# SBUF-to-SBUF DMA duplication of the low-rank adapter rows (t and B) in the first phase, addressed through bitcast views of the float32r tensors

A Trainium2 kernel in raw Bass, reviewed for correctness before it was run.

## The reference

~~~python
import numpy as np
import jax
import jax.numpy as jnp
def _softmax(x, axis=-1):
    return jax.nn.softmax(x, axis=axis)
def _gelu(x):
    return jax.nn.gelu(x, approximate=True)
def _silu(x):
    return jax.nn.silu(x)
def _sigmoid(x):
    return jax.nn.sigmoid(x)
def _layernorm(x, axis=-1, eps=1e-05):
    m = jnp.mean(x, axis=axis, keepdims=True)
    v = jnp.var(x, axis=axis, keepdims=True)
    return (x - m) / jnp.sqrt(v + eps)
def _scatter_add(tgt, idx, src, axis=0):
    return tgt.at[idx].add(src)
def _segment_sum(src, seg, n):
    return jax.ops.segment_sum(src, seg, n)
kernel_name = 'mk_adaln_ffn_d2_seqx_r8_12a081'
def setup_inputs(seed: int=0):
    np.random.seed(seed)
    _w = jnp.asarray
    def _rec_inputs():
        import jax
        import jax.numpy as jnp
        _rk = jax.random.key(seed)
        x = 7.22e-05 + 1 * jax.random.normal(jax.random.fold_in(_rk, 1), (8, 128, 512), jnp.float32)
        _lenS = 128 - jax.random.randint(jax.random.fold_in(_rk, 7), (8,), 0, max(1, 128 // 4) + 1, jnp.int32)
        _lenS2 = 128 - jax.random.randint(jax.random.fold_in(_rk, 8), (8,), 0, max(1, 128 // 4) + 1, jnp.int32)
        itok_B_2_6 = jax.random.randint(jax.random.fold_in(_rk, 11), (8,), 2, 7, jnp.int32)
        itok_B_0_23 = jax.random.randint(jax.random.fold_in(_rk, 12), (8,), 0, 24, jnp.int32)
        return (x, itok_B_2_6, itok_B_0_23)
    x, itok_B_2_6, itok_B_0_23 = _rec_inputs()
    def _L0_cond_setup():
        import jax, jax.numpy as jnp
        import numpy as np
        B, N, H, F = (4, 64, 512, 1376)
        L, R, RANK = (1, 16, 16)
        SCALE = 0.5
        key = jax.random.key(seed)
        ks = jax.random.split(key, 12)
        nrm = lambda k, shape, fan: jax.random.normal(k, shape, jnp.float32) * fan ** (-0.5)
        inp = {'x': jax.random.normal(ks[0], (B, N, H), jnp.float32), 'W_gate': nrm(ks[1], (F, H), H), 'W_up': nrm(ks[2], (F, H), H), 'W_down': nrm(ks[3], (H, F), F), 'A_gate': nrm(ks[4], (L, R, RANK, H), H), 'B_gate': nrm(ks[5], (L, R, F, RANK), RANK), 'A_up': nrm(ks[6], (L, R, RANK, H), H), 'B_up': nrm(ks[7], (L, R, F, RANK), RANK), 'A_down': nrm(ks[8], (L, R, RANK, F), F), 'B_down': nrm(ks[9], (L, R, H, RANK), RANK), 'lora_indices': jax.random.randint(ks[10], (B,), 0, R), 'layer_idx': 0}
        return inp
    _L0_cond_all = _L0_cond_setup()
    _L0_cond_in = {k: v for k, v in _L0_cond_all.items() if k in ('W_gate', 'W_up', 'W_down', 'A_gate', 'B_gate', 'A_up', 'B_up', 'A_down', 'B_down')}
    del _L0_cond_all
    def _L0_ffn_setup():
        import jax, jax.numpy as jnp
        import numpy as np
        B, S, H, I, R = (4, 32, 512, 1792, 4)
        def _anemll_linear(x, w, su, sv):
            w_eff = w * (su @ sv)
            return jnp.einsum('bsh,oh->bso', x, w_eff)
        key = jax.random.key(seed)
        ks = jax.random.split(key, 10)
        sd = 0.02
        return {'x': jax.random.normal(ks[0], (B, S, H), dtype=jnp.float32), 'gate_w': jax.random.normal(ks[1], (I, H), dtype=jnp.float32) * sd, 'gate_su': jax.random.normal(ks[2], (I, R), dtype=jnp.float32) * 0.5, 'gate_sv': jax.random.normal(ks[3], (R, H), dtype=jnp.float32) * 0.5, 'up_w': jax.random.normal(ks[4], (I, H), dtype=jnp.float32) * sd, 'up_su': jax.random.normal(ks[5], (I, R), dtype=jnp.float32) * 0.5, 'up_sv': jax.random.normal(ks[6], (R, H), dtype=jnp.float32) * 0.5, 'down_w': jax.random.normal(ks[7], (H, I), dtype=jnp.float32) * sd, 'down_su': jax.random.normal(ks[8], (H, R), dtype=jnp.float32) * 0.5, 'down_sv': jax.random.normal(ks[9], (R, I), dtype=jnp.float32) * 0.5}
    _L0_ffn_all = _L0_ffn_setup()
    _L0_ffn_in = {k: v for k, v in _L0_ffn_all.items() if k in ('gate_w', 'gate_su', 'gate_sv', 'up_w', 'up_su', 'up_sv', 'down_w', 'down_su', 'down_sv')}
    del _L0_ffn_all
    def _L1_cond_setup():
        import jax, jax.numpy as jnp
        import numpy as np
        R = 16
        ALPHA = 32
        SCALING = ALPHA / R
        SLOTS = 32
        IN_F = 512
        OUT_F = 512
        B, T = (8, 128)
        key = jax.random.key(seed)
        k1, k2, k3, k4, k5, k6 = jax.random.split(key, 6)
        x = jax.random.normal(k1, (B, T, IN_F), dtype=jnp.float32)
        adapter_mapping = jax.random.randint(k2, (B,), 0, SLOTS, dtype=jnp.int32)
        W = jax.random.normal(k3, (OUT_F, IN_F), dtype=jnp.float32) * 0.02
        b = jax.random.normal(k4, (OUT_F,), dtype=jnp.float32) * 0.02
        lora_As = jax.random.normal(k5, (SLOTS, IN_F, R), dtype=jnp.float32) * 0.02
        lora_Bs = jax.random.normal(k6, (SLOTS, R, OUT_F), dtype=jnp.float32) * 0.02
        return {'x': x, 'adapter_mapping': adapter_mapping, 'W': W, 'b': b, 'lora_As': lora_As, 'lora_Bs': lora_Bs}
    _L1_cond_all = _L1_cond_setup()
    _L1_cond_in = {k: v for k, v in _L1_cond_all.items() if k in ('W', 'b', 'lora_As', 'lora_Bs')}
    del _L1_cond_all
    def _L1_ffn_setup():
        import jax, jax.numpy as jnp
        import numpy as np
        H = 512
        I = 1792
        G = 128
        def dequant(q, s, g=G):
            O, In = q.shape
            return (q.reshape(O, In // g, g).astype(s.dtype) * s[:, :, None]).reshape(O, In)
        key = jax.random.key(seed)
        ks = jax.random.split(key, 7)
        x = jax.random.normal(ks[0], (2, 256, H), dtype=jnp.float32)
        def mk_qlinear(kq, ksc, out_d, in_d):
            q = jax.random.randint(kq, (out_d, in_d), -8, 8, dtype=jnp.int32)
            s = jax.random.uniform(ksc, (out_d, in_d // G), dtype=jnp.float32, minval=0.005, maxval=0.02)
            return (q, s)
        gate_q, gate_s = mk_qlinear(ks[1], ks[2], I, H)
        up_q, up_s = mk_qlinear(ks[3], ks[4], I, H)
        down_q, down_s = mk_qlinear(ks[5], ks[6], H, I)
        return {'x': x, 'gate_q': gate_q, 'gate_s': gate_s, 'up_q': up_q, 'up_s': up_s, 'down_q': down_q, 'down_s': down_s}
    _L1_ffn_all = _L1_ffn_setup()
    _L1_ffn_in = {k: v for k, v in _L1_ffn_all.items() if k in ('gate_q', 'gate_s', 'up_q', 'up_s', 'down_q', 'down_s')}
    del _L1_ffn_all
    return {'x': x, 'itok_B_2_6': itok_B_2_6, 'itok_B_0_23': itok_B_0_23, 'L0_cond_W_gate': _L0_cond_in['W_gate'], 'L0_cond_W_up': _L0_cond_in['W_up'], 'L0_cond_W_down': _L0_cond_in['W_down'], 'L0_cond_A_gate': _L0_cond_in['A_gate'], 'L0_cond_B_gate': _L0_cond_in['B_gate'], 'L0_cond_A_up': _L0_cond_in['A_up'], 'L0_cond_B_up': _L0_cond_in['B_up'], 'L0_cond_A_down': _L0_cond_in['A_down'], 'L0_cond_B_down': _L0_cond_in['B_down'], 'L0_ffn_gate_w': _L0_ffn_in['gate_w'], 'L0_ffn_gate_su': _L0_ffn_in['gate_su'], 'L0_ffn_gate_sv': _L0_ffn_in['gate_sv'], 'L0_ffn_up_w': _L0_ffn_in['up_w'], 'L0_ffn_up_su': _L0_ffn_in['up_su'], 'L0_ffn_up_sv': _L0_ffn_in['up_sv'], 'L0_ffn_down_w': _L0_ffn_in['down_w'], 'L0_ffn_down_su': _L0_ffn_in['down_su'], 'L0_ffn_down_sv': _L0_ffn_in['down_sv'], 'L1_cond_W': _L1_cond_in['W'], 'L1_cond_b': _L1_cond_in['b'], 'L1_cond_lora_As': _L1_cond_in['lora_As'], 'L1_cond_lora_Bs': _L1_cond_in['lora_Bs'], 'L1_ffn_gate_q': _L1_ffn_in['gate_q'], 'L1_ffn_gate_s': _L1_ffn_in['gate_s'], 'L1_ffn_up_q': _L1_ffn_in['up_q'], 'L1_ffn_up_s': _L1_ffn_in['up_s'], 'L1_ffn_down_q': _L1_ffn_in['down_q'], 'L1_ffn_down_s': _L1_ffn_in['down_s']}
def reference(x, itok_B_2_6, itok_B_0_23, L0_cond_W_gate, L0_cond_W_up, L0_cond_W_down, L0_cond_A_gate, L0_cond_B_gate, L0_cond_A_up, L0_cond_B_up, L0_cond_A_down, L0_cond_B_down, L0_ffn_gate_w, L0_ffn_gate_su, L0_ffn_gate_sv, L0_ffn_up_w, L0_ffn_up_su, L0_ffn_up_sv, L0_ffn_down_w, L0_ffn_down_su, L0_ffn_down_sv, L1_cond_W, L1_cond_b, L1_cond_lora_As, L1_cond_lora_Bs, L1_ffn_gate_q, L1_ffn_gate_s, L1_ffn_up_q, L1_ffn_up_s, L1_ffn_down_q, L1_ffn_down_s):
    import jax
    import jax.numpy as jnp
    def _L0_cond_ref(x, W_gate, W_up, W_down, A_gate, B_gate, A_up, B_up, A_down, B_down, lora_indices, layer_idx):
        import jax, jax.numpy as jnp
        import numpy as np
        B, N, H, F = (4, 64, 512, 1376)
        L, R, RANK = (1, 16, 16)
        SCALE = 0.5
        def lora_add(base, inp, A, B):
            Ab = A[layer_idx][lora_indices]
            Bb = B[layer_idx][lora_indices]
            t = jnp.einsum('bri,bni->bnr', Ab, inp)
            return base + jnp.einsum('bor,bnr->bno', Bb, t) * SCALE
        gate = lora_add(jnp.einsum('bnh,fh->bnf', x, W_gate), x, A_gate, B_gate)
        up = lora_add(jnp.einsum('bnh,fh->bnf', x, W_up), x, A_up, B_up)
        act = jax.nn.silu(gate) * up
        down = lora_add(jnp.einsum('bnf,hf->bnh', act, W_down), act, A_down, B_down)
        return down
    def _L0_ffn_ref(x, gate_w, gate_su, gate_sv, up_w, up_su, up_sv, down_w, down_su, down_sv):
        import jax, jax.numpy as jnp
        import numpy as np
        B, S, H, I, R = (4, 32, 512, 1792, 4)
        def _anemll_linear(x, w, su, sv):
            w_eff = w * (su @ sv)
            return jnp.einsum('bsh,oh->bso', x, w_eff)
        a = _anemll_linear(x, gate_w, gate_su, gate_sv)
        b = _anemll_linear(x, up_w, up_su, up_sv)
        d = jax.nn.silu(a) * b
        return _anemll_linear(d, down_w, down_su, down_sv)
    def _L1_cond_ref(x, adapter_mapping, W, b, lora_As, lora_Bs):
        import jax, jax.numpy as jnp
        import numpy as np
        R = 16
        ALPHA = 32
        SCALING = ALPHA / R
        SLOTS = 32
        IN_F = 512
        OUT_F = 512
        B, T = (8, 128)
        base_out = jnp.einsum('bti,oi->bto', x, W) + b
        A = lora_As[adapter_mapping]
        Bm = lora_Bs[adapter_mapping]
        lora_h = jnp.einsum('bti,bir->btr', x, A)
        lora_out = jnp.einsum('btr,bro->bto', lora_h, Bm)
        return base_out + lora_out * SCALING
    def _L1_ffn_ref(x, gate_q, gate_s, up_q, up_s, down_q, down_s):
        import jax, jax.numpy as jnp
        import numpy as np
        H = 512
        I = 1792
        G = 128
        def dequant(q, s, g=G):
            O, In = q.shape
            return (q.reshape(O, In // g, g).astype(s.dtype) * s[:, :, None]).reshape(O, In)
        Wg = dequant(gate_q, gate_s)
        Wu = dequant(up_q, up_s)
        Wd = dequant(down_q, down_s)
        gate_score = jax.nn.silu(jnp.einsum('bsh,ih->bsi', x, Wg))
        intermediate = gate_score * jnp.einsum('bsh,ih->bsi', x, Wu)
        return jnp.einsum('bsi,hi->bsh', intermediate, Wd)
    x = x + _L0_ffn_ref(_L0_cond_ref(x, L0_cond_W_gate, L0_cond_W_up, L0_cond_W_down, L0_cond_A_gate, L0_cond_B_gate, L0_cond_A_up, L0_cond_B_up, L0_cond_A_down, L0_cond_B_down, itok_B_2_6, 0), L0_ffn_gate_w, L0_ffn_gate_su, L0_ffn_gate_sv, L0_ffn_up_w, L0_ffn_up_su, L0_ffn_up_sv, L0_ffn_down_w, L0_ffn_down_su, L0_ffn_down_sv)
    x = x + _L1_ffn_ref(_L1_cond_ref(x, itok_B_0_23, L1_cond_W, L1_cond_b, L1_cond_lora_As, L1_cond_lora_Bs), L1_ffn_gate_q, L1_ffn_gate_s, L1_ffn_up_q, L1_ffn_up_s, L1_ffn_down_q, L1_ffn_down_s)
    return x
_drawn_inputs = setup_inputs
def setup_inputs(seed=0):
    import zlib
    import numpy as np
    out = dict(_drawn_inputs(seed))
    spreads = {}
    factors = {}
    for name, (base, spread) in spreads.items():
        noise = np.random.default_rng([zlib.crc32(name.encode()), seed]).standard_normal(out[name].shape)
        drawn = base * np.exp(spread * noise) if base else spread * noise
        out[name] = jnp.asarray(drawn.astype(out[name].dtype))
    for name, factor in factors.items():
        out[name] = (out[name] * factor).astype(out[name].dtype)
    return out
~~~

## The kernel before

This version read memory that it had not written, or went out of bounds:

~~~text
RuntimeError: Attempt to read data for sbuf tensor t_bits_110 (id: 67) accessed memory that's potentially conflicting with
  - t_rows_109 (line 105, 
~~~

Parts that the change does not touch are left out, as marked.

~~~python
from collections import namedtuple
from contextlib import ExitStack
import concourse.bass as bass
from concourse import mybir
F32 = mybir.dt.float32
F32R = mybir.dt.float32r
I32 = mybir.dt.int32
ALU = mybir.AluOpType
ACT = mybir.ActivationFunctionType
P = 128
H = 512
HK = H // P
TOK = 1024
CT = 512
CH = TOK // CT
NB = 8
BC = NB // CH
R = 16
RB = BC * R
F0 = 1376
F1 = 1792
F0_TAIL = F0 - F0 // P * P
NKD = (F0 + P - 1) // P
SR = 4
WT = 1024
ACT_TILES = 7
NT1 = F1 // P
UQ = 2
KQ = 5
DQ_UP = (HK - UQ) * P
DQ_DOWN = (ACT_TILES - KQ) * P
GQ = HK + UQ
PACK = F1 + H
CUT = 6
BA = CUT * 2 * P
BB = 2 * F0 + H - BA
BP = 2 * P
NBP = NKD + H // BP
PAIRS = NB // 2
PT = TOK // PAIRS
PR = 2 * R
assert 4 * PR == P
WARM = 12
Phase = namedtuple("Phase", "name kind layer part tiles first t0 s0 g0 d0 m0 raw0 loads prep")
# ... lines 45 to 62 left out
        phases.append(Phase(name, kind, layer, part, tiles, first, t0, s0, g0, d0, m0, tuple(raw0), loads, prep))
        for j in range(tiles):
            raw0[(s0 + j) % 2] += 16 * loads
        t0 += tiles
        s0 += tiles
        if kind == "gate_up":
            g0 += CH * tiles
        else:
            d0 += CH * tiles
        if prep == "scale":
            m0 += tiles
    return phases
Group = namedtuple("Group", "n name k by m ea ev")
def plan_groups():
    gate_up = [("g", 0, "a"), ("g", 1, "v"), ("u", 0, "a"), ("g", 2, "v"), ("u", 1, "v"), ("u", 2, "a"), ("u", 3, "v"), ("g", 3, "v")]
    groups = []
    def add(n, name, k, by):
        last = groups[-1] if groups else None
        ea, ev = (last.ea, last.ev) if last else (0, 0)
        groups.append(Group(n, name, k, by, len(groups), ea + (by == "a"), ev + (by == "v")))
    for part in range(2):
        n = part * (ACT_TILES + HK)
        for j in range(ACT_TILES):
            for name, k, by in gate_up:
                add(n + j, name, k, by)
        n += ACT_TILES
        for o, ks in ((0, range(5)), (1, range(5)), (0, (5,)), (1, (5,)), (0, (6,)), (1, (6,)), (2, range(7)), (3, range(7))):
            for k in ks:
                if (part, o) == (1, HK - 1):
                    add(n + o, "l", k, "a" if k == 0 else "v")
                else:
                    add(n + o, "d", k, "a" if k in (0, 2) else "v")
    return groups
def adaln_ffn(nc, d, out):
    phases = plan_phases()
    following = dict(zip(phases, phases[1:]))
    groups = plan_groups()
    group_of = {(g.n, g.name, g.k): g for g in groups}
    named = {ph.name: ph for ph in phases}
    with ExitStack() as ctx:
        at = {}
        def place(name, shape, dt, offset):
            return nc.alloc_sbuf_tensor_at(name, shape, dt, offset=offset)
        def region(name, size):
            at[name] = at["top"]
            at["top"] += size
        def sem(name):
            return ctx.enter_context(nc.semaphore(name))
        KB = 1024
        at["top"] = (nc.sbuf_base + 63) // 64 * 64
        for name, size in (("h", 32 * KB), ("xp", 16 * KB), ("act_hi", ACT_TILES * 4 * KB), ("act_lo", ACT_TILES * 4 * KB),
                           ("w", 24 * KB), ("gated", 4 * KB), ("lora0", 11 * KB + BB * PAIRS * 4),
                           ("t", 8 * KB), ("t_hi", 4 * KB), ("mask", 2 * KB), ("pack", 4 * (F1 + 3 * H)), ("lora_b1", 8 * KB), ("small", 896)):
            region(name, size)
        h_hi = place("h_hi", [P, HK, TOK], F32R, at["h"])
        h_lo = place("h_lo", [P, HK, TOK], F32R, at["h"] + 16 * KB)
        xp = place("xp", [P, HK, TOK], F32, at["xp"])
        act_hi = place("act_hi", [P, ACT_TILES, TOK], F32R, at["act_hi"])
        act_lo = place("act_lo", [P, ACT_TILES, TOK], F32R, at["act_lo"])
        w_hi = place("w_hi", [P, 2, WT], F32R, at["w"])
        w_lo = place("w_lo", [P, 2, WT], F32R, at["w"] + 8 * KB)
        w_raw = place("w_raw", [P, 2, WT], F32, at["w"] + 16 * KB)
        gated = place("gated", [P, CH, CT], F32, at["gated"])
        warm = place("warm", [P, CT], F32R, at["gated"])
        a_dn = place("a_dn", [P, NKD, CH, 2 * RB], F32R, at["lora0"])
        b_rows = place("b_rows", [P, PAIRS, BB], F32R, at["lora0"] + 11 * KB)
        b_raw = place("b_raw", [P, PAIRS, BB], F32, at["lora0"] + 11 * KB)
        y_hi = place("y_hi", [P, HK, TOK], F32R, at["lora0"])
        y_lo = place("y_lo", [P, HK, TOK], F32R, at["lora0"] + 16 * KB)
        a1 = place("a1", [P, HK, CH, 2 * RB], F32R, at["lora0"] + 32 * KB)
        a1_raw = place("a1_raw", [P, NB, HK * R], F32, at["lora0"])
        b1_hi = place("b1_hi", [P, PAIRS, H], F32R, at["lora0"] + 4 * KB)
        b1_rows = place("b1_rows", [P, PAIRS, H], F32R, at["lora_b1"])
        b1_raw = place("b1_raw", [P, PAIRS, H], F32, at["lora_b1"])
        x_at = dict(zip((2, 6, 4, 3), range(at["h"], at["h"] + 32 * KB, 8 * KB)))
        x_at.update(zip((5, 1, 7), range(at["lora0"] + 11 * KB, at["lora0"] + 35 * KB, 8 * KB)))
        x_hi, x_lo = ({n: place(f"x{n}_{part}", [P, HK // 2, CT], F32R, x_at[n] + 4 * KB * at_half) for n in x_at}
                      for at_half, part in enumerate(("hi", "lo")))
        x_total = {n: place(f"x{n}_total", [P, HK // 2, CT], F32, x_at[n] + 4 * KB) for n in (6, 4, 3, 1, 7)}
        w7_hi, w7_lo = ([place(f"w7_{part}{s}", [P, 7 * 2 * P], F32R, place_of) for s, place_of in enumerate(places)]
                        for part, places in (("hi", (at["lora0"], at["w"])), ("lo", (at["lora_b1"], at["w"] + 7 * KB))))
        w_raw_first = place("w_raw_first", [P, WT], F32, x_at[7])
        w7_total = [place(f"w7_total{s}", [P, 7 * 2 * P], F32, place_of) for s, place_of in enumerate((at["lora_b1"], at["w"] + 7 * KB))]
        spare = [[at["gated"], at["gated"] + 2 * KB] + [at["t"] + 2 * KB * n for n in range(4)],
                 [at["t_hi"], at["t_hi"] + 2 * KB, at["lora0"] + 7 * KB, at["lora0"] + 9 * KB, at["lora0"] + 35 * KB, at["w"] + 14 * KB]]
        m2_copy, diff, part_sum, up0, gate0, gate1 = ([place(f"{name}_{s}", [P, CT], F32, spare[s][n]) for s in range(2)]
                                                      for n, name in enumerate(("m2_copy", "diff", "part_sum", "up0", "gate0", "gate1")))
        b_down = place("b_down", [P, PAIRS, H], F32R, at["act_hi"] + 20 * KB)
        t_hi = place("t_hi", [P, CH, CT], F32R, at["t_hi"])
        t_rows = place("t_rows", [P, 2, TOK], F32R, at["t"])
        t_bits = place("t_bits", [P, 2, TOK], F32, at["t"])
        gate_sum = place("gate_sum", [P, 4, TOK], F32, at["h"])
        up_sum = place("up_sum", [P, 3, TOK], F32, at["h"] + 16 * KB)
        up_more = place("up_more", [P, 2, TOK], F32, at["w"])
        last_q = place("last_q", [P, ACT_TILES * P], I32, at["act_hi"] + 24 * KB)
        last_f = place("last_f", [P, ACT_TILES * P], F32, at["act_hi"] + 20 * KB)
        s_wide = place("s_wide", [P, P * ACT_TILES], F32, at["lora0"] + 12 * KB)
        s_row = nc.dram_tensor("s_row", (1, P * ACT_TILES), F32, kind="Internal").ap()
        last_cut = 4 * P
        last_hi, last_lo = ([place(f"last_{part}{n}", [P, size], F32R, where) for n, (size, where) in
                             enumerate(zip((last_cut, ACT_TILES * P - last_cut), places))]
                            for part, places in (("hi", (at["w"] + 10 * KB, at["w"] + 14 * KB)), ("lo", (at["lora0"] + 36 * KB, at["mask"]))))
        down_sum = place("down_sum", [P, 3, TOK], F32, at["t"])
        down_more = [place(f"down_more{n}", [P, TOK], F32, x) for n, x in enumerate((at["lora_b1"], at["lora_b1"] + 4 * KB, at["h"] + 28 * KB))]
        w_int = place("w_int", [P, 2, WT], I32, at["w"] + 16 * KB)
        w_q = place("w_q", [P, 3, WT], F32R, at["pack"])
        seg_mask = place("seg_mask", [P, CT], F32, at["mask"])
        pack_long = place("pack_long", [P, F1], F32R, at["pack"])
        pack_short = place("pack_short", [P, 3, H], F32R, at["pack"] + 4 * F1)
        a_dn_raw = place("a_dn_raw", [P, NB, NKD * R], F32, at["xp"])
        pack_raw = place("pack_raw", [P, PACK], F32, at["xp"] + 4 * NB * NKD * R)
        a_gu_raw = place("a_gu_raw", [P, NB, HK * 2 * R], F32, at["act_hi"] + 20 * KB)
        a_gu_hi = place("a_gu_hi", [P, HK, CH, 2, BC, R], F32R, at["act_lo"] + 16 * KB)
        a_gu_lo = place("a_gu_lo", [P, HK, CH, 2, BC, R], F32R, at["act_lo"] + 20 * KB)
        b_hi = place("b_hi", [P, 2, PAIRS, BP], F32R, at["lora_b1"])
        short_hi = place("short_hi", [P, H], F32R, at["act_lo"] + 24 * KB)
        short_part = place("short_part", [P, H], F32, at["act_lo"] + 26 * KB)
        small = at["small"]
        ids0 = place("ids0", [1, NB], I32, small)
        ids1 = place("ids1", [1, NB], I32, small + 32)
        bias = place("bias", [P, HK], F32, small + 64)
        row_id = place("row_id", [P, 4], I32, small + 96)
        silu_first = place("silu_first", [P, 1], F32, small + 192)
        sel = place("sel", [P, 12], F32, small + 128)
        s_group = place("s_group", [P, NT1, HK + 2], F32, small + 192)
        s_up = place("s_up", [P, 2, NT1], F32, small + 544)
        s_down = place("s_down", [P, HK * NT1], F32, small + 672)
        assert small + 896 <= nc.sbuf_usable_end
        ps_gates, ps_ups, ps_downs = (ctx.enter_context(nc.psum_tensor(f"ps_{n}", [P, TOK], F32)) for n in ("gate", "up", "down"))
        ps_m = ctx.enter_context(nc.psum_tensor("ps_m", [P, WT], F32))
        ps_gate, ps_up, ps_down = ([ps[:, c * CT:(c + 1) * CT] for c in range(CH)] for ps in (ps_gates, ps_ups, ps_downs))
        group_banks = [ps_gates, ps_m, ps_downs, ps_ups]
        seven_banks = [(ps_up[0], ps_gate[1], ps_gate[0]), (ps_down[1], ps_down[0], ps_up[1])]
        raw_in, first_raw_in = [sem(f"raw_in{s}") for s in range(2)], sem("first_raw_in")
        warm_zero = sem("warm_zero")
        w_first_in = [sem(f"w_first_in{g}") for g in range(2)]
        x_in = [[sem(f"x_in{c}{k}") for k in range(HK)] for c in range(CH)]
        start_hi, start_lo = sem("start_hi"), sem("start_lo")
        x_again = sem("x_again")
        ids_in = [sem(f"ids_in{layer}") for layer in range(2)]
        bias_in, s_in = sem("bias_in"), sem("s_in")
        a_gu_in, b_in = ([sem(f"{n}{c}") for c in range(CH)] for n in ("a_gu_in", "b_in"))
        a_dn_in, b_again_in = sem("a_dn_in"), sem("b_again_in")
        a1_in, b1_in = sem("a1_in"), sem("b1_in")
        pack_zero, pack_in = sem("pack_zero"), sem("pack_in")
        mask_step, mask_ready = sem("mask_step"), sem("mask_ready")
        rows_ready = sem("rows_ready")
        sel_step = sem("sel_step")
        a_gu_hi_done, a_gu_ready = sem("a_gu_hi_done"), sem("a_gu_ready")
        a_dn_hi_done, a_dn_ready = sem("a_dn_hi_done"), sem("a_dn_ready")
        b_hi_done, b_step, b_ready, b_copied = sem("b_hi_done"), sem("b_step"), sem("b_ready"), sem("b_copied")
        t_copied = [sem(f"t_copied{c}") for c in range(CH)]
        a1_hi_done, a1_ready = sem("a1_hi_done"), sem("a1_ready")
        b1_hi_done, b1_step, b1_ready = sem("b1_hi_done"), sem("b1_step"), sem("b1_ready")
        pack_hi_done, pack_step, pack_ready = sem("pack_hi_done"), sem("pack_step"), sem("pack_ready")
        m_ready = sem("m_ready")
        w_prod = sem("w_prod")
        w_hi_done, w_ready = sem("w_hi_done"), sem("w_ready")
        gate_ready, up_ready = sem("gate_ready"), sem("up_ready")
        silu_done, prod_done = sem("silu_done"), sem("prod_done")
        act_hi_done, act_ready = sem("act_hi_done"), sem("act_ready")
        down_ready = sem("down_ready")
        x_summed, x_hi_done, x_ready = sem("x_summed"), sem("x_hi_done"), sem("x_ready")
        w_summed, piece_hi_done, piece_ready = sem("w_summed"), sem("piece_hi_done"), sem("piece_ready")
        seven_done, m2_copied, gate0_silu, gate1_silu = sem("seven_done"), sem("m2_copied"), sem("gate0_silu"), sem("gate1_silu")
        diff_done, part_done, rest_done = sem("diff_done"), sem("part_done"), sem("rest_done")
        gate1_done, up0_done = sem("gate1_done"), sem("up0_done")
        base_done = sem("base_done")
        int_in = [sem(f"int_in{s}") for s in range(2)]
        int_done = sem("int_done")
        group_ready = sem("group_ready")
        act_read, dve_read = sem("act_read"), sem("dve_read")
        gate_done, up_done = sem("gate_done"), sem("up_done")
        half_done = [sem(f"half_done{c}") for c in range(CH)]
        unit_hi_done, unit_ready = sem("unit_hi_done"), sem("unit_ready")
        more_added, out_sum = sem("more_added"), sem("out_sum")
        s_row_in, s_wide_in, last_in = sem("s_row_in"), sem("s_wide_in"), sem("last_in")
        last_f_done, last_scaled, last_hi_done, last_ready = sem("last_f_done"), sem("last_scaled"), sem("last_hi_done"), sem("last_ready")
        rest_ready, last_sum = sem("rest_ready"), sem("last_sum")
        sum_done = sem("sum_done")
        h_hi_done, h_ready = sem("h_hi_done"), sem("h_ready")
# ... lines 244 to 265 left out
        def b_piece(ph, j):
            return ph.first + j
        def piece_cols(p):
            start = (p if p < CUT else p - CUT) * BP
            if p >= NKD:
# ... lines 271 to 274 left out
        def piece_rows(p):
            return (b_rows, piece_cols(p)) if p < NKD else (b_down, slice((p - NKD) * BP, (p - NKD + 1) * BP))
        def next_piece(ph, j):
            p = {"cond gate/up a": j + 2, "cond down a": CUT + j - 1, "cond gate/up b": CUT + j + 3}[ph.name]
            first, last = (3, CUT) if ph.name == "cond gate/up a" else (CUT, NBP)
            return p if first <= p < last else None
        def pair_tokens(pair):
            return slice(pair * PT, (pair + 1) * PT)
        def quarter(n):
            return slice(n * PR, (n + 1) * PR)
        def unit_banks(ph, i, jj, c):
            if ph is phases[0] and isinstance(i, int) and 2 * i + jj == 1:
# ... lines 287 to 370 left out
            return ph is phases[0] and 2 * i + jj < 2
        def first_phase_weights(prepare, j, slot_free=lambda count: None):
            first = phases[0]
            if j == 1:
                slot_free(CH * 2)
                prepare(first, 1, 1)
            elif j > 2:
                slot_free(CH * j)
                prepare(*((first, (j + 1) // 2, (j + 1) % 2) if j + 1 < first.tiles else (following[first], 0, 0)))
        def load_a_gu(eng, b):
            e = eng.value_load(ids0[0:1, b:b + 1], min_val=0, max_val=d["a_gu"].shape[0] - 1)
            eng.dma_start(a_gu_raw[:, b, :], d["a_gu"][ds(e, 1)].rearrange("a p n -> (a p) n")).then_inc(a_gu_in[b // BC], 16)
        def load_b(eng, b, part, done):
            e = eng.value_load(ids0[0:1, b:b + 1], min_val=0, max_val=d["b0"].shape[0] - 1)
            row = 3 * PR + b % 2 * R
            n, start = (BA, 0) if part == 0 else (BB, BA)
            eng.dma_start(b_raw[row:row + R, b // 2, 0:n],
                          d["b0"][ds(e, 1)].rearrange("a r n -> (a r) n")[:, start:start + n]).then_inc(done, 16)
        block = ctx.enter_context(nc.Block())
        @block.sync
        def _(sp):
            def load_tile(ph, i, jj):
                s = slot(ph, jj, i)
                if ph.name == "ffn0 gate/up a" and isinstance(i, int) and 2 * i + jj == 1:
                    sp.wait_ge(w_ready, ph.t0 - 2)
                elif not isinstance(i, int) or ph.t0 + 2 * i + jj > 2:
                    sp.wait_ge(w_ready, ph.t0 + 2 * i + jj - 2)
                elif ph.t0 + 2 * i + jj == 2:
                    sp.wait_ge(start_lo, started("w", 1))
                n = columns(ph)
                if ph.kind == "gate_up":
                    f = ph.first + 2 * i + jj
                    if widths(ph, i, jj) == F0_TAIL:
                        sp.dma_start(w_raw[:, s, :].rearrange("p (g f) -> p g f", f=P)[:, :, 0:F0_TAIL],
                                     d["cond_gu_tail"].rearrange("p (g f) -> p g f", f=F0_TAIL)).then_inc(raw_in[s], 16)
                        return
                    src = {"cond": d["cond_gu"], "ffn0": d["ffn0_gu"]}[ph.layer]
                    sp.dma_start(w_raw[:, s, :], src[ds(f, 1)].rearrange("a p n -> (a p) n")).then_inc(raw_in[s], 16)
                    return
                o = 2 * i + jj
                if ph.layer == "cond":
                    src = d[("cond_dn_a", "cond_dn_b")[ph.part]]
                    main = src.shape[2]
                    sp.dma_start(w_raw[:, s, 0:main], src[o]).then_inc(raw_in[s], 16)
                    if ph.part:
                        sp.dma_start(w_raw[0:F0_TAIL, s, main:n], d["cond_dn_tail"][o]).then_inc(raw_in[s], 16)
                elif ph.layer == "cond1":
                    sp.dma_start(w_raw[:, s, 0:n], d["cond1_w"][o]).then_inc(raw_in[s], 16)
                else:
                    sp.dma_start(w_raw[:, s, 0:n], d["ffn0_dn"][ph.part, o]).then_inc(raw_in[s], 16)
            for n, item in enumerate(start):
                if n == 2:
                    sp.dma_start(ids0[:, :], d["ids0"]).then_inc(ids_in[0], 16)
                if item[0] == "w":
                    half = slice(item[1] * HK * P, (item[1] + 1) * HK * P)
                    sp.dma_start(w_raw[:, 0, half], d["cond_gu"][0][:, half]).then_inc(w_first_in[item[1]], 16)
                else:
                    _, c, k = item
                    sp.dma_start(xp[:, k, chunk(c)], d["x"][k][:, chunk(c)]).then_inc(x_in[c][k], 16)
            sp.wait_ge(ids_in[0], 16)
            for b in range(BC, NB):
                load_a_gu(sp, b)
            load_tile(phases[0], 0, 1)
            for b in range(BC, NB):
                load_b(sp, b, 0, b_in[b // BC])
            sp.dma_start(ids1[:, :], d["ids1"]).then_inc(ids_in[1], 16)
            for ph in phases:
                if ph.name == "cond1":
                    sp.dma_start(bias[:, :], d["cond1_b"]).then_inc(bias_in, 16)
                    sp.dma_start(s_down[:, :], d["ffn1_down_s"]).then_inc(s_in, 16)
                    sp.dma_start(s_group[:, :, :], d["ffn1_group_s"].rearrange("t p g -> p t g")).then_inc(s_in, 16)
                    for k in range(2):
                        sp.dma_start(s_up[:, k, :], d["ffn1_up_s"][:, k * P:(k + 1) * P].rearrange("t p -> p t"),
                                     allow_slow_non_contiguous=True).then_inc(s_in, 16)
                    sp.wait_ge(seven_done, 7 * 2 * ACT_TILES)
                    sp.wait_ge(s_row_in, 16)
                    sp.dma_start(s_wide[:, :], s_row.to_broadcast([P, P * ACT_TILES])).then_inc(s_wide_in, 16)
                if ph.name == "ffn0 down a":
                    col = (HK - 1) * NT1 + ACT_TILES
                    sp.dma_start(s_row.rearrange("a (p k) -> (a p) k", k=ACT_TILES),
                                 d["ffn1_down_s"][:, col:col + ACT_TILES]).then_inc(s_row_in, 16)
                    sp.wait_ge(x_ready, len(x_pieces))
                    sp.dma_start(xp[:, :, :], d["x"].rearrange("k p n -> p k n")).then_inc(x_again, 16)
                unloaded = 0
                if ph is phases[0]:
                    for j in range(2, 4):
                        load_tile(ph, j // 2, j % 2)
                    unloaded = 2
                    for c in range(CH):
                        sp.wait_ge(t_hi_rows, c + 1)
                        sp.dma_start(t_bits[quarter(1), :, chunk(c)], t_bits[quarter(0), :, chunk(c)]).then_inc(t_copied[c], 16)
                        sp.wait_ge(t_lo_rows_done, c + 1)
                        sp.dma_start(t_bits[quarter(3), :, chunk(c)], t_bits[quarter(2), :, chunk(c)]).then_inc(t_copied[c], 16)
                    for p in range(NBP):
                        if by_copy(p):
                            sp.wait_ge(b_ready, p + 1)
                            sp.dma_start(b_raw[2 * PR:4 * PR, :, piece_cols(p)], b_raw[0:2 * PR, :, piece_cols(p)]).then_inc(b_copied, 16)
                if ph.name == "ffn0 gate/up a":
                    load_tile(ph, 0, 1)
                    unloaded = 1
                pairs = ph.tiles // 2
                if ph.kind == "gate_up":
                    with sp.Fori(unloaded, pairs) as i:
                        load_tile(ph, i, 0)
                        load_tile(ph, i, 1)
                    if ph.tiles % 2:
                        load_tile(ph, pairs, 0)
                else:
                    for o in range(ph.tiles):
                        load_tile(ph, o // 2, o % 2)
                        if ph.name == "cond1" and o == 2:
                            sp.wait_ge(down_ready, ph.d0)
                            sp.dma_start(last_q[:, :], d["ffn1_dn"][1, HK - 1]).then_inc(last_in, 16)
                        if ph.name == "cond down b" and o == 1:
                            sp.wait_ge(b_ready, NBP)
                            sp.wait_ge(up_ready, CH * NKD)
                            sp.dma_start(w_raw_first[:, :], d["ffn0_gu"][0]).then_inc(first_raw_in, 16)
            cond1 = named["cond1"]
            for n in range(2 * (ACT_TILES + HK)):
                part, j = divmod(n, ACT_TILES + HK)
                if n < 2:
                    sp.wait_ge(w_ready, cond1.t0 + HK - 2 + n)
                else:
                    sp.wait_ge(int_done, n - 1)
                src = d["ffn1_gu"][ACT_TILES * part + j] if j < ACT_TILES else d["ffn1_dn"][part, j - ACT_TILES]
                sp.dma_start(w_int[:, int_slot(n), 0:stored_columns(n)], src).then_inc(int_in[int_slot(n)], 16)
            for o in range(HK):
                for c in range(CH):
                    if o < HK - 1:
                        sp.wait_ge(out_sum, HK + o + 1 + (o == HK - 2 and c))
                    else:
                        sp.wait_ge(last_sum, c + 1)
                    tokens = chunk(c) if (o, c) != (HK - 1, 1) else slice(CT, CT + CT // 2)
                    sp.dma_start(out[o][:, tokens], xp[:, o, tokens]).then_inc(out_done, 16)
            sp.wait_ge(last_sum, 3)
            sp.dma_start(out[HK - 1][:, CT + CT // 2:TOK], xp[:, HK - 1, CT + CT // 2:TOK]).then_inc(out_done, 16)
            sp.wait_ge(out_done, 16 * (CH * HK + 1))
        @block.gpsimd
        def _(pool):
            pool.wait_ge(ids_in[0], 16)
            for b in range(BC):
                load_a_gu(pool, b)
            for b in range(BC):
                load_b(pool, b, 0, b_in[b // BC])
            nc.gpsimd.memset(seg_mask[:, :], 1.0).then_inc(mask_step, 1)
            pool.wait_ge(mask_step, 1)
            for n in range(2):
                segs = seg_mask[n * RB:(n + 1) * RB, :].rearrange("p (s n) -> p s n", s=BC)
                nc.gpsimd.affine_select(out=segs, in_=segs, compare_op=ALU.is_ge, fill=0.0, base=0,
                                        pattern=[[-R, BC], [0, P]], channel_multiplier=1).then_inc(mask_step, 1)
                pool.wait_ge(mask_step, n + 2)
                nc.gpsimd.affine_select(out=segs, in_=segs, compare_op=ALU.is_ge, fill=0.0, base=R - 1,
                                        pattern=[[R, BC], [0, P]], channel_multiplier=-1).then_inc(mask_ready, 1)
                pool.wait_ge(mask_ready, n + 1)
            nc.gpsimd.iota(row_id[:, 0:1], [[0, 1]], base=0, channel_multiplier=1).then_inc(rows_ready, 1)
            pool.wait_ge(start_lo, len(start))
            for b in range(NB):
                e = pool.value_load(ids0[0:1, b:b + 1], min_val=0, max_val=d["a_dn"].shape[0] - 1)
                full = (NKD - 1) * R
                pool.dma_start(a_dn_raw[:, b, 0:full], d["a_dn"][ds(e, 1)].rearrange("a p n -> (a p) n")).then_inc(a_dn_in, 16)
                pool.dma_start(a_dn_raw[0:F0_TAIL, b, full:full + R],
                               d["a_dn_tail"][ds(e, 1)].rearrange("a p n -> (a p) n")).then_inc(a_dn_in, 16)
            nc.gpsimd.memset(pack_raw[:, :], 0.0).then_inc(pack_zero, 1)
            pool.wait_ge(pack_zero, 1)
            for q in range(3):
                for v in range(4):
                    row = 32 * q + SR * v
                    pool.dma_start(pack_raw[row:row + SR, :], d["factors"][q]).then_inc(pack_in, 16)
            pool.wait_ge(up_ready, CH * CUT)
            for b in range(NB):
                load_b(pool, b, 1, b_again_in)
            pool.wait_ge(ids_in[1], 16)
            def seven_sums(ph, j):
                q = tile_of(ph, j)
                raw, low = seven_raw(ph, j), w7_total[j % 2]
                pool.wait_ge(w_prod, w_prod_count(ph, 0, j))
                if j == 1:
                    pool.wait_ge(down_ready, ph.d0)
                pool.wait_ge(seven_done, 7 * (q if j == 0 else q - 1))
                half = raw.rearrange("p (r h n) -> p r h n", r=2, h=2)
                nc.gpsimd.tensor_tensor(low[:, pieces[1]].rearrange("p (r n) -> p r n", r=2), half[:, :, 0],
                                        half[:, 0:1, 1].to_broadcast([P, 2, 2 * P]), ALU.add).then_inc(w_summed, 1)
                nc.gpsimd.tensor_tensor(low[:, 12 * P:14 * P], raw[:, 4 * P:6 * P], raw[:, 6 * P:8 * P], ALU.add).then_inc(w_summed, 1)
                nc.gpsimd.tensor_tensor(low[:, 8 * P:12 * P], raw[:, 0:4 * P], raw[:, 4 * P:8 * P], ALU.subtract).then_inc(w_summed, 1)
            def seven_act_lo(ph, j, c):
                pool.wait_ge(act_hi_done, products_done(ph, j) + c + 1)
                value = (up0, gate1)[c][j % 2]
# ... lines 558 to 572 left out
            for b in range(NB):
                e = pool.value_load(ids1[0:1, b:b + 1], min_val=0, max_val=d["a1"].shape[0] - 1)
                pool.dma_start(a1_raw[:, b, :], d["a1"][ds(e, 1)].rearrange("a p n -> (a p) n")).then_inc(a1_in, 16)
                row = 3 * PR + b % 2 * R
                pool.dma_start(b1_raw[row:row + R, b // 2, :], d["b1"][ds(e, 1)].rearrange("a r n -> (a r) n")).then_inc(b1_in, 16)
            def unit_join(u):
# ... lines 579 to 613 left out
        def _(act):
# ... lines 615 to 629 left out
            def hi_of_b(p):
                cols = piece_cols(p)
                n = cols.stop - cols.start
                if p == 0:
# ... lines 634 to 637 left out
                if p == CUT:
                    act.wait_ge(b_again_in, 16 * NB)
                raw = b_raw[quarter(3), :, cols]
                rows, to = piece_rows(p)
                nc.scalar.activation(b_hi[quarter(3), p % 2, :, 0:n], raw, ACT.Copy)
                last = nc.scalar.activation(rows[quarter(0), :, to], raw, ACT.Copy)
                if not by_copy(p):
                    last = nc.scalar.activation(rows[quarter(2), :, to], raw, ACT.Copy)
                last.then_inc(b_hi_done, 1)
            def hi_of_t(base, c, nets):
# ... lines 648 to 650 left out
                for g in range(nets):
                    for half in range(2):
                        for row in (0, 1) if nets == 1 else (0,):
                            last = nc.scalar.activation(t_rows[quarter(row), g, pair_tokens(2 * c + half)],
                                                        gated[quarter(2 * g + half), c, pair_tokens(half)], ACT.Copy)
                last.then_inc(t_hi_rows, 1)
            def hi_of_b1(pair):
                act.wait_ge(b1_in, 16 * NB)
                raw = b1_raw[quarter(3), pair, :]
                nc.scalar.activation(b1_hi[quarter(3), pair, :], raw, ACT.Copy)
                nc.scalar.activation(b1_rows[quarter(0), pair, :], raw, ACT.Copy)
                nc.scalar.activation(b1_rows[quarter(2), pair, :], raw, ACT.Copy).then_inc(b1_hi_done, 1)
            def hi_of_a1():
                act.wait_ge(a1_in, 16 * NB)
# ... lines 665 to 929 left out
        def _(dve):
# ... lines 931 to 946 left out
            def lo_of_b(p):
                cols = piece_cols(p)
                dve.wait_ge(b_hi_done, p + 1)
                raw, hi = b_raw[quarter(3), :, cols], b_hi[quarter(3), p % 2, :, 0:cols.stop - cols.start]
                rows, to = piece_rows(p)
                if by_copy(p):
                    lo(rows[quarter(1), :, to], raw, hi).then_inc(b_ready, 1)
                    return
                lo(rows[quarter(1), :, to], raw, hi).then_inc(b_step, 1)
                dve.wait_ge(b_step, p + 1 - sum(by_copy(n) for n in range(p)))
                lo(rows[quarter(3), :, to], raw, hi).then_inc(b_ready, 1)
            def lo_of_t(base, c, nets):
                dve.wait_ge(t_hi_done, base + c + 1)
                for g in range(nets):
                    for half in range(2):
                        rows, cols = quarter(2 * g + half), pair_tokens(half)
                        for row in (2, 3) if nets == 1 else (2,):
                            last = lo(t_rows[quarter(row), g, pair_tokens(2 * c + half)], gated[rows, c, cols], t_hi[rows, c, cols])
                last.then_inc(t_lo_rows_done, 1)
            def lo_of_b1(pair):
                dve.wait_ge(b1_hi_done, pair + 1)
                raw, hi = b1_raw[quarter(3), pair, :], b1_hi[quarter(3), pair, :]
                lo(b1_rows[quarter(1), pair, :], raw, hi).then_inc(b1_step, 1)
                dve.wait_ge(b1_step, pair + 1)
                lo(b1_rows[quarter(3), pair, :], raw, hi).then_inc(b1_ready, 1)
            def lo_of_a1():
                for c in range(CH):
# ... lines 974 to 1368 left out
        def _(pe):
# ... lines 1370 to 1380 left out
            def adapters(ps, m, b, col, g, c):
                for half in range(2):
                    pair = 2 * c + half
                    last = nc.tensor.matmul(ps[0:m, pair_tokens(half)], b[:, pair, col:col + m], t_rows[:, g, pair_tokens(pair)],
                                            start=False, stop=half == 1)
                return last
# ... lines 1387 to 1469 left out
            def gate_up_adapters(ps, m, ph, j, g, c):
                pe.wait_ge(t_copied[c], 16 * 2)
                if by_copy(b_piece(ph, j)):
                    pe.wait_ge(b_copied, 16 * (b_piece(ph, j) + 1))
                else:
                    pe.wait_ge(b_ready, b_piece(ph, j) + 1)
                return adapters(ps, m, b_rows, piece_cols(b_piece(ph, j)).start + g * m, g, c)
            def unit_base(ph, j, c):
                s = slot(ph, j, 0)
# ... lines 1479 to 1657 left out
def _lay_out(i):
# ... lines 1659 to 1683 left out
    arrays = {
        "x": i["x"].reshape(TOK, H).T.reshape(HK, P, TOK),
        "ids0": i["itok_B_2_6"].reshape(1, NB),
        "ids1": i["itok_B_0_23"].reshape(1, NB),
# ... lines 1688 to 1711 left out
def kernel(**inputs):
# ... lines 1713 to 1717 left out
    d = {k: nc.dram_tensor(f"in_{k}", v.shape, mybir.dt.from_np(v.dtype), kind="ExternalInput").ap() for k, v in arrays.items()}
    out = nc.dram_tensor("out_t", (HK, P, TOK), F32, kind="ExternalOutput").ap()
    adaln_ffn(nc, d, out)
    r = run_bass_kernel_spmd(nc, [{f"in_{k}": v for k, v in arrays.items()}], core_ids=[0])
    got = r.results[0]["out_t"]
    return np.ascontiguousarray(got.reshape(H, TOK).T.reshape(NB, TOK // NB, H))
~~~

## The change

The adapter matmul stacks hi and lo parts of B and t over four 32-partition quarters, so half of those rows are copies of the other half. In the first phase the SP queue duplicates them by DMA, which spares ScalarE and VectorE that work. The copies now address `t_rows` and `b_rows` themselves through `.bitcast(F32)` views. The separate alias `t_bits` is gone, `b_raw` is no longer used for the copies, and a plain non-casting HWDGE copy still moves the bits.

~~~diff
--- before.py
+++ after.py
@@ -149,9 +149,8 @@
                                                       for n, name in enumerate(("m2_copy", "diff", "part_sum", "up0", "gate0", "gate1")))
         b_down = place("b_down", [P, PAIRS, H], F32R, at["act_hi"] + 20 * KB)
         t_hi = place("t_hi", [P, CH, CT], F32R, at["t_hi"])
         t_rows = place("t_rows", [P, 2, TOK], F32R, at["t"])
-        t_bits = place("t_bits", [P, 2, TOK], F32, at["t"])
         gate_sum = place("gate_sum", [P, 4, TOK], F32, at["h"])
         up_sum = place("up_sum", [P, 3, TOK], F32, at["h"] + 16 * KB)
         up_more = place("up_more", [P, 2, TOK], F32, at["w"])
         last_q = place("last_q", [P, ACT_TILES * P], I32, at["act_hi"] + 24 * KB)
@@ -457,15 +456,15 @@
                         load_tile(ph, j // 2, j % 2)
                     unloaded = 2
                     for c in range(CH):
                         sp.wait_ge(t_hi_rows, c + 1)
-                        sp.dma_start(t_bits[quarter(1), :, chunk(c)], t_bits[quarter(0), :, chunk(c)]).then_inc(t_copied[c], 16)
+                        sp.dma_start(t_rows[quarter(1), :, chunk(c)].bitcast(F32), t_rows[quarter(0), :, chunk(c)].bitcast(F32)).then_inc(t_copied[c], 16)
                         sp.wait_ge(t_lo_rows_done, c + 1)
-                        sp.dma_start(t_bits[quarter(3), :, chunk(c)], t_bits[quarter(2), :, chunk(c)]).then_inc(t_copied[c], 16)
+                        sp.dma_start(t_rows[quarter(3), :, chunk(c)].bitcast(F32), t_rows[quarter(2), :, chunk(c)].bitcast(F32)).then_inc(t_copied[c], 16)
                     for p in range(NBP):
                         if by_copy(p):
                             sp.wait_ge(b_ready, p + 1)
-                            sp.dma_start(b_raw[2 * PR:4 * PR, :, piece_cols(p)], b_raw[0:2 * PR, :, piece_cols(p)]).then_inc(b_copied, 16)
+                            sp.dma_start(b_rows[2 * PR:4 * PR, :, piece_cols(p)].bitcast(F32), b_rows[0:2 * PR, :, piece_cols(p)].bitcast(F32)).then_inc(b_copied, 16)
                 if ph.name == "ffn0 gate/up a":
                     load_tile(ph, 0, 1)
                     unloaded = 1
                 pairs = ph.tiles // 2
~~~

## The check

The check is the build for the chip, then a run in the instruction-level simulator with its race detector on. The run must end, and the outputs must be finite and agree with the reference within bounds. The ways it can end:

A. it passes
B. a data race: two accesses to the same memory (SBUF, PSUM or DRAM) that nothing orders, a PSUM bank conflict among them
C. a semaphore race: a wait that different increments can meet, or an increment or clear that is not ordered with a wait and can change what the wait sees
D. deadlock or hang: instructions wait on each other for ever, whether the build finds the cycle, the simulator stops, or the run times out
E. NaN or inf turns up in an output or on the way
F. wrong values: finite, but they differ from the reference by more than the check allows
G. a read of memory that was never written or still holds another tile's data, or an access out of bounds
H. the build refuses the kernel: no space, an operand or instruction that the hardware rules do not allow, or a check of the builder such as low-precision accumulation
I. the chip stops the program with an error

## The review, before the run

**The earlier fault.** The simulator refused a read through `t_bits` of bytes written through `t_rows`. Both ends now name `t_rows`. The B copy had the same defect, because it read through `b_raw` bytes that were written as `b_rows`. It is repaired the same way. No remaining DMA reads an alias here.

**Layout.** `adapters` contracts 128 partitions. The t quarters become hi, hi, lo, lo (1←0, 3←2). The B quarters become hi, lo, hi, lo (64:128←0:64). The product is hi·hi + lo·hi + hi·lo + lo·lo, as intended. Source and destination shapes match: [32, 2, 512] for t and [64, 4, n] for B. Partitions come from dim 0 only. Safe.

**Initialised sources.**
- With `nets == 2`, `hi_of_t` writes quarter 0 for both g and both halves, so all of `chunk(c)` is written.
- `lo_of_t` does the same for quarter 2.
- `hi_of_b` and `lo_of_b` write quarters 0 and 1 for all pairs of the piece.

Safe.

**Order for t.** ScalarE's last write increments `t_hi_rows`. SP waits `c + 1` and copies. SP then waits `t_lo_rows_done, c + 1` and copies again. PE waits `t_copied[c], 16 * 2`, the full total of the only two DMAs on that semaphore. Safe.

**Order for B.** The copy overwrites quarter 3, which still holds the raw rows.
- VectorE waits `b_hi_done, p + 1`, reads raw, then increments `b_ready`. SP waits `b_ready, p + 1`, so both raw readers are finished.
- The part-1 reload into `b_raw` waits `up_ready, CH * CUT`. That is behind PE's waits on every copied piece used by then.
- `b_step` is corrected for skipped pieces by `sum(by_copy(n) for n in range(p))`.

No plain data race seen.

**Counts on `b_copied`.** This is the place that deserves the least trust. Every copied piece adds 16 to one semaphore, and PE waits `16 * (b_piece(ph, j) + 1)`, a running count.
- SP waits for `b_ready` between copies but never for the previous copy to complete. With two copied pieces, DMA 0 and DMA 1 can both be in flight.
- PE's wait for 16 can then be met by DMA 1's increments, or by a mix of the two. The Trainium skill (DMA: Bandwidth & Descriptors) says DMAs on one queue need not complete in order, and that each in-flight buffer needs its own semaphore.
- The final total is sound; the intermediate values are not.
- Elsewhere the kernel avoids this. `x_in` has one semaphore per chunk and k, `w_first_in` has one per half, `raw_in` and `int_in` have one per slot, and `t_copied` has one per c.
- `by_copy` is not shown. If it holds only for piece 0 there is no ambiguity, but the `p + 1` formula and the running sum suggest several pieces.
- This path had not run to its end, since the previous version stopped at a `t_bits` read.

**Dtypes at build.** Float32r destinations cast, and casts are SWDGE only, so F32 views on both ends are needed for SP. The remaining doubt is that the matmul operands `t_rows` and `b_rows` now have a writer whose output dtype is plain float32. A verifier that wants float32r producers for float32r matmuls could object. Under the old alias names it could not see this. The bits themselves are already rounded, so numerics are unchanged.

**Deadlock.** SP blocks on `b_ready` before it loads tiles 4 onward. Tiles 0–3 are already issued. Pieces 0–2 seem to be prepared at the start, since `next_piece` begins at 3. A prefix of three or fewer therefore cannot wait on tile 4. A longer prefix might, which cannot be checked here.

**Bounds and space.** Removing `t_bits` frees no region and moves nothing. Bitcasting between 4-byte dtypes keeps shapes. Safe.

Chances: A 31%, B 6%, C 33%, D 4%, E 1%, F 3%, G 5%, H 16%, I 1%.

Forecast: C

## The result

The version failed with a semaphore race.

~~~text
SemaphoreRace: PE (I-3772) waits for semaphore $142 b_copied >= 16, which can be met by SP (I-288) (incremented it to 16) and also by SP (I-290) (incremented it to 32): on hardware the wait may pass after either.
~~~

## The repair

A later version passed the same check. Against the failing version:

~~~diff
--- before.py
+++ after.py
@@ -203,19 +203,20 @@
         a_gu_in, b_in = ([sem(f"{n}{c}") for c in range(CH)] for n in ("a_gu_in", "b_in"))
         a_dn_in, b_again_in = sem("a_dn_in"), sem("b_again_in")
         a1_in, b1_in = sem("a1_in"), sem("b1_in")
         pack_zero, pack_in = sem("pack_zero"), sem("pack_in")
         mask_step, mask_ready = sem("mask_step"), sem("mask_ready")
         rows_ready = sem("rows_ready")
         sel_step = sem("sel_step")
         a_gu_hi_done, a_gu_ready = sem("a_gu_hi_done"), sem("a_gu_ready")
         a_dn_hi_done, a_dn_ready = sem("a_dn_hi_done"), sem("a_dn_ready")
-        b_hi_done, b_step, b_ready, b_copied = sem("b_hi_done"), sem("b_step"), sem("b_ready"), sem("b_copied")
+        b_hi_done, b_step, b_ready = sem("b_hi_done"), sem("b_step"), sem("b_ready")
+        b_copied = [sem(f"b_copied{p}") for p in range(3)]
         t_copied = [sem(f"t_copied{c}") for c in range(CH)]
         a1_hi_done, a1_ready = sem("a1_hi_done"), sem("a1_ready")
         b1_hi_done, b1_step, b1_ready = sem("b1_hi_done"), sem("b1_step"), sem("b1_ready")
         pack_hi_done, pack_step, pack_ready = sem("pack_hi_done"), sem("pack_step"), sem("pack_ready")
         m_ready = sem("m_ready")
         w_prod = sem("w_prod")
         w_hi_done, w_ready = sem("w_hi_done"), sem("w_ready")
         gate_ready, up_ready = sem("gate_ready"), sem("up_ready")
         silu_done, prod_done = sem("silu_done"), sem("prod_done")
@@ -264,19 +265,19 @@
             return ph.raw0[slot(ph, jj, i)] + 16 * ph.loads * (i + jj // 2 + 1)
         def b_piece(ph, j):
             return ph.first + j
         def piece_cols(p):
             start = (p if p < CUT else p - CUT) * BP
             if p >= NKD:
                 start -= 2 * (P - F0_TAIL)
             return slice(start, start + (2 * F0_TAIL if p == NKD - 1 else BP))
         def by_copy(p):
-            return p < 3
+            return p < len(b_copied)
         def piece_rows(p):
             return (b_rows, piece_cols(p)) if p < NKD else (b_down, slice((p - NKD) * BP, (p - NKD + 1) * BP))
         def next_piece(ph, j):
             p = {"cond gate/up a": j + 2, "cond down a": CUT + j - 1, "cond gate/up b": CUT + j + 3}[ph.name]
             first, last = (3, CUT) if ph.name == "cond gate/up a" else (CUT, NBP)
             return p if first <= p < last else None
         def pair_tokens(pair):
             return slice(pair * PT, (pair + 1) * PT)
         def quarter(n):
@@ -457,19 +458,19 @@
                     unloaded = 2
                     for c in range(CH):
                         sp.wait_ge(t_hi_rows, c + 1)
                         sp.dma_start(t_rows[quarter(1), :, chunk(c)].bitcast(F32), t_rows[quarter(0), :, chunk(c)].bitcast(F32)).then_inc(t_copied[c], 16)
                         sp.wait_ge(t_lo_rows_done, c + 1)
                         sp.dma_start(t_rows[quarter(3), :, chunk(c)].bitcast(F32), t_rows[quarter(2), :, chunk(c)].bitcast(F32)).then_inc(t_copied[c], 16)
                     for p in range(NBP):
                         if by_copy(p):
                             sp.wait_ge(b_ready, p + 1)
-                            sp.dma_start(b_rows[2 * PR:4 * PR, :, piece_cols(p)].bitcast(F32), b_rows[0:2 * PR, :, piece_cols(p)].bitcast(F32)).then_inc(b_copied, 16)
+                            sp.dma_start(b_rows[2 * PR:4 * PR, :, piece_cols(p)].bitcast(F32), b_rows[0:2 * PR, :, piece_cols(p)].bitcast(F32)).then_inc(b_copied[p], 16)
                 if ph.name == "ffn0 gate/up a":
                     load_tile(ph, 0, 1)
                     unloaded = 1
                 pairs = ph.tiles // 2
                 if ph.kind == "gate_up":
                     with sp.Fori(unloaded, pairs) as i:
                         load_tile(ph, i, 0)
                         load_tile(ph, i, 1)
                     if ph.tiles % 2:
@@ -1463,19 +1464,19 @@
                             pe.wait_ge(x_ready, x_count(n, k))
                         cols = slice(seven_cols(n) + k * P, seven_cols(n) + (k + 1) * P)
                         nc.tensor.matmul(banks[n][:, :], w7_hi[s][:, cols], x_hi[n][:, k, :], start=not more and k == 0, stop=False, skip_group_check=more)
                         nc.tensor.matmul(banks[n][:, :], w7_hi[s][:, cols], x_lo[n][:, k, :], start=False, stop=False, skip_group_check=more)
                         last = nc.tensor.matmul(banks[n][:, :], w7_lo[s][:, cols], x_hi[n][:, k, :], start=False, stop=k == 1, skip_group_check=more)
                     last.then_inc(seven_done, 1)
             def gate_up_adapters(ps, m, ph, j, g, c):
                 pe.wait_ge(t_copied[c], 16 * 2)
                 if by_copy(b_piece(ph, j)):
-                    pe.wait_ge(b_copied, 16 * (b_piece(ph, j) + 1))
+                    pe.wait_ge(b_copied[b_piece(ph, j)], 16)
                 else:
                     pe.wait_ge(b_ready, b_piece(ph, j) + 1)
                 return adapters(ps, m, b_rows, piece_cols(b_piece(ph, j)).start + g * m, g, c)
             def unit_base(ph, j, c):
                 s = slot(ph, j, 0)
                 for g, ps in enumerate(unit_banks(ph, 0, j, c)):
                     def input_ready(k, c=c, g=g):
                         if j == 0:
                             pe.wait_ge(start_lo, max(started("w", g), started("x", c, k)))
~~~

## Which parts matter

Each of these was run through the same check:

- the repair without its part at lines 273 to 273 (from `return p < 3`) of the failing version: passed the check

## Why

**The fault.** Three DMAs share one semaphore, and the reader waits for running totals of it. In the failing version SP issues, for each copied piece,

`sp.dma_start(b_rows[2 * PR:4 * PR, :, piece_cols(p)].bitcast(F32), ...).then_inc(b_copied, 16)`

and PE waits

`pe.wait_ge(b_copied, 16 * (b_piece(ph, j) + 1))`

The line that the repair replaces shows `return p < 3` in `by_copy`, so pieces 0, 1 and 2 are copied. Their waits are for 16, 32 and 48.

**How the message arises.** `b_copied` is raised only in this loop. The raise to 16 is therefore the copy of piece 0, and the raise to 32 is the copy of piece 1. Between the two DMAs SP executes only `sp.wait_ge(b_ready, p + 1)`. That orders the second DMA after VectorE's work on piece 1, but not after the completion of the first DMA.

Both copies can be in flight at once. The count of 16 can then be made up in part by the second copy's completions, and PE's wait for piece 0 does not say which rows have landed. The tool says exactly this: `b_copied >= 16` "can be met by SP (I-288) (incremented it to 16) and also by SP (I-290) (incremented it to 32)".

By the same arithmetic the wait for 32 is ambiguous against the third copy. The run stopped at the first report and does not show it. The wait for 48 is the full total and would be sound.

**Why `t_copied` is not at fault.** Two DMAs raise `t_copied[c]`, but PE waits for `16 * 2`, everything that the printed code ever adds. The printed code reads no partial count of it.

**Where it came from.** The increment and the wait were already in the version before. That version stopped on the read through `t_bits`. The change removed that fault, and the run then got as far as this one.

**The repair.** Three lines matter together:
- `b_copied = [sem(f"b_copied{p}") for p in range(3)]` makes one semaphore per copied piece.
- `.then_inc(b_copied[p], 16)` gives each semaphore a single DMA.
- `pe.wait_ge(b_copied[b_piece(ph, j)], 16)` waits for that DMA's full count.

With one DMA per semaphore, 16 can mean only that this piece has landed. This cures the missing order; it does not merely quiet the checker.

The change of `return p < 3` to `return p < len(b_copied)` has no part in it. Both give pieces 0 to 2, and the repair without that line passed. It only ties the predicate to the length of the list.

**Other ways, not run.** PE could wait for 48 before it uses any copied piece, provided that pieces 1 and 2 become ready without waiting for PE's use of piece 0, which the lines left out would have to show. SP could also wait for each copy's completion before it issues the next. Both would give up some overlap.

**What is not settled.** Whether the wait for 32 would also have been reported, and how often the wrong rows would really be read, no run shows. The dtype doubt is closed: the failing version was built and simulated with the `.bitcast(F32)` operands, and the repaired version passed with them.

## On a chip

Harm is possible on a chip: PE could start the adapter matmul of piece 0 while some of partitions 64 to 127 of its `b_rows` columns still hold old contents, in quarter 3 the unsplit B rows, and give wrong sums without an error. The Trainium skill (DMA: Bandwidth & Descriptors) reports this for two DMAs in flight on one semaphore, observed on trn2 as partitions still stale after the wait. No hardware run of this kernel is shown, so how often the timing would allow it is open.

## The review in hindsight

The forecast was right, and it named the semaphore, the wait and the mechanism. The deciding step was "SP waits for `b_ready` between copies but never for the previous copy to complete", together with "PE's wait for 16 can then be met by DMA 1's increments". The comparison with `t_copied`, where only the full total is awaited, kept the suspicion on the right semaphore.

The margin was thin, 33% against 31% for a pass, because `by_copy` stood in lines left out. More could have been drawn from what was printed. The review noted that pieces 0–2 seem to be prepared at the start, since `next_piece` begins at 3, but used this only for the deadlock question. Beside the loop `for p in range(NBP): if by_copy(p):` and the formula `16 * (b_piece(ph, j) + 1)`, it also pointed to several copied pieces.

The 16% given to a build refusal over float32r producers did not come true; the build accepted the F32 views.

## What to carry to other kernels

For every semaphore that DMAs raise, list all the DMAs that can be in flight together and compare each wait with the total they add. A wait for less than that total does not say which of them has landed, unless something makes each DMA start after the one before it has completed. Being issued from one queue does not replace that, so give each DMA in flight that is awaited separately its own semaphore. When a change removes the fault that stopped a run early, check the counts on the code behind it as if they were new.
